# A change to a kernel

A Trainium2 kernel in raw Bass. Each change is traced through the code before it is run; then its result is given, and at the end why.

## The inputs

From the reference program:

~~~python
kernel_name = 'mk_gnn_preln_d1_gnn_r32_4bff94'
_drawn_inputs = setup_inputs
def setup_inputs(seed: int=0):
    np.random.seed(seed)
    _w = jnp.asarray
    def _rec_inputs():
        import jax
        import jax.numpy as jnp
        _gk = jax.random.key(seed)
        x = -1.686e-05 + 1 * jax.random.normal(jax.random.fold_in(_gk, 1), (3125, 160), jnp.float32)
        _s = jax.random.randint(jax.random.fold_in(_gk, 2), (25000,), 0, 3125, jnp.int32)
        _d = jax.random.randint(jax.random.fold_in(_gk, 3), (25000,), 0, 3125, jnp.int32)
        _loop = jnp.arange(3125, dtype=jnp.int32)
        src = jnp.concatenate([_s, _d, _loop])
        dst = jnp.concatenate([_d, _s, _loop])
        _o = jnp.argsort(dst, stable=True)
        src = src[_o]
        dst = dst[_o]
        edge_attr_4 = -0.000107899 + 1.00008 * jax.random.normal(jax.random.fold_in(_gk, 11), (53125, 4), jnp.float32)
        edge_attr_8 = jax.random.uniform(jax.random.fold_in(_gk, 12), (53125, 8), jnp.float32, 0.0, 1)
        return (x, src, dst, edge_attr_4, edge_attr_8)
    x, src, dst, edge_attr_4, edge_attr_8 = _rec_inputs()
    def _L0_gnn_setup():
        import jax, jax.numpy as jnp
        import numpy as np
        N = 50000
        E = 25000
        MUL0 = 64
        MUL1 = 32
        NB = 8
        HID = 64
        WNUM = MUL0 + MUL0 + MUL1 + MUL1
        D_IN = MUL0 + 3 * MUL1
        AVG_DEG = E / N
        key = jax.random.key(seed)
        ks = jax.random.split(key, 16)
        p = lambda i, s: jax.random.normal(ks[i], s, jnp.float32)
        return {'node_features': p(0, (N, D_IN)), 'edge_sh': p(1, (E, 4)), 'edge_embed': jax.random.uniform(ks[2], (E, NB), jnp.float32), 'W1_s': p(3, (MUL0, MUL0)), 'W1_v': p(4, (MUL1, MUL1)), 'fc_w1': p(5, (NB, HID)), 'fc_b1': jnp.zeros((HID,), jnp.float32), 'fc_w2': p(6, (HID, WNUM)) * 0.1, 'fc_b2': jnp.zeros((WNUM,), jnp.float32), 'W2_s': p(7, (96, 96)), 'W2_v': p(8, (96, MUL1)), 'Wsc_s': p(9, (MUL0, 96)), 'Wsc_v': p(10, (MUL1, MUL1)), 'edge_index': jax.random.randint(ks[11], (2, E), 0, N)}
    _L0_gnn_all = _L0_gnn_setup()
    _L0_gnn_in = {k: v for k, v in _L0_gnn_all.items() if k in ('W1_s', 'W1_v', 'fc_w1', 'fc_b1', 'fc_w2', 'fc_b2', 'W2_s', 'W2_v', 'Wsc_s', 'Wsc_v')}
    del _L0_gnn_all
    return {'x': x, 'src': src, 'dst': dst, 'edge_attr_4': edge_attr_4, 'edge_attr_8': edge_attr_8, 'L0_gnn_W1_s': _L0_gnn_in['W1_s'], 'L0_gnn_W1_v': _L0_gnn_in['W1_v'], 'L0_gnn_fc_w1': _L0_gnn_in['fc_w1'], 'L0_gnn_fc_b1': _L0_gnn_in['fc_b1'], 'L0_gnn_fc_w2': _L0_gnn_in['fc_w2'], 'L0_gnn_fc_b2': _L0_gnn_in['fc_b2'], 'L0_gnn_W2_s': _L0_gnn_in['W2_s'], 'L0_gnn_W2_v': _L0_gnn_in['W2_v'], 'L0_gnn_Wsc_s': _L0_gnn_in['Wsc_s'], 'L0_gnn_Wsc_v': _L0_gnn_in['Wsc_v']}
def setup_inputs(seed=0):
    import zlib
    import numpy as np
    out = dict(_drawn_inputs(seed))
    spreads = {'L0_gnn_fc_b1': (0.0, 0.1), 'L0_gnn_fc_b2': (0.0, 0.1)}
    factors = {}
    for name, (base, spread) in spreads.items():
        noise = np.random.default_rng([zlib.crc32(name.encode()), seed]).standard_normal(out[name].shape)
        drawn = base * np.exp(spread * noise) if base else spread * noise
        out[name] = jnp.asarray(drawn.astype(out[name].dtype))
    for name, factor in factors.items():
        out[name] = (out[name] * factor).astype(out[name].dtype)
    return out
~~~

## The kernel

This version passes the check below. Parts that the changes do not touch are left out, as marked.

~~~python
from contextlib import ExitStack
import concourse.bass as bass
from concourse import mybir
F32 = mybir.dt.float32
I32 = mybir.dt.int32
ALU = mybir.AluOpType
ACT = mybir.ActivationFunctionType
AX = mybir.AxisListType
N = 3125
E = 53125
D = 160
S0, V0, NC = 64, 32, 3
VD = V0 * NC
NB, HID, WN = 8, 64, 192
TE = 128
QT = 4
NQ = -(-E // (TE * QT))
NT = NQ * QT
EP = NT * TE
SLOTS = 4
NI = NQ // SLOTS
WIN = 12
AC = 4
NTN = 125
NN = N // NTN
WIDE = 112
G = 5
NG = NN // G
LEAD = 3
EPS = 1e-5
ZEROS, ZERO_DMA = 2048, 8192
WARM_NODES = 17
MINB_AT = 20
PC = 320
RAW_FROM = 2
NR = NI - RAW_FROM
RG = 6
HEAD_RAW = 2
assert NR % RG == 0
assert NI * SLOTS == NQ and NN * NTN == N and NG * G == NN and NI - LEAD == NN - 2
def build(nc, x, src_t, dst_t, dst_q, sh_t, emb_t, w1s, w1v, fc1, fb1, fc2, fb2, w2s, w2v, wscs, wscv, out):
    ctx = ExitStack()
    with ctx:
        def sb(name, shape, dt=F32):
            return ctx.enter_context(nc.sbuf_tensor(name, shape, dt))
        def sem(name):
            return ctx.enter_context(nc.semaphore(name))
# ... lines 48 to 65 left out
        sh_sb = sb("sh_sb", [128, NT + QT, 4])
        iota = sb("iota", [128, WIN])
        M = sb("M", [128, QT, WIN])
        S = sb("S", [128, 2, QT, WIN, 4])
        base = sb("base", [1, NT])
        base_i = sb("base_i", [1, NT], I32)
        widest_i = sb("widest_i", [1, 1], I32)
        agg = sb("agg", [128, (N + WIN) * AC])
        ps = ctx.enter_context(nc.psum_tensor("ps", [128, 8, 512], F32))
# ... lines 75 to 81 left out
        raw_mean = sb("raw_mean", [128, NR])
        raw_rstd = sb("raw_rstd", [128, NR])
        table = nc.dram_tensor("table", [N, D], F32, kind="Internal").ap()
        agg_v = agg[:, 0:N * AC].rearrange("p (n c) -> p n c", c=AC)
        xv = x.rearrange("(t p) d -> p t d", p=NTN)
        tablev = table.rearrange("(t p) d -> p t d", p=NTN)
        def vec(ap):
            return ap.rearrange("p (m c) -> p c m", c=NC)
        tmp = ctx.enter_context(ExitStack())
        def sbt(name, shape, dt=F32):
            return tmp.enter_context(nc.sbuf_tensor(name, shape, dt))
# ... lines 93 to 137 left out
        TABLE_IN = 32 * len(stores)
        def hT_ps(t):
            return ps[0:VD, t % 4, 0:2 * NTN].rearrange("p (a n) -> p a n", a=2)
# ... lines 141 to 145 left out
        with nc.Block() as block:
            @block.sync
            def _(sp):
                sp.dma_start(src_sb[:, :], src_t).then_inc(s_src, 16)
                for g in range(NG):
                    for lo, hi in ((0, WIDE), (WIDE, NTN)):
                        sp.dma_start(x_sb[lo:hi, g * G:g * G + G, :], xv[lo:hi, g * G:g * G + G, :]).then_inc(s_x[g], 16)
                sp.dma_start(dq[:, :, :], dst_q).then_inc(s_dq, 16)
                sp.dma_start(dst_sb[:, :], dst_t).then_inc(s_idx, 16)
                sp.dma_start(sh_sb[:, :, :], sh_t).then_inc(s_idx, 16)
                sp.wait_ge(s_agg, 1)
                for lo in range(0, ZERO_DMA, ZEROS):
                    sp.dma_start(agg[:, lo:lo + ZEROS], zeros[:, :]).then_inc(s_clear, 16)
                sp.wait_ge(s_oz, 1)
                for dst, w in other_loads:
                    sp.dma_start(dst, w).then_inc(s_wo, 16)
                for t0, t1, pairs in stores:
                    sp.wait_ge(s_sb, pairs)
                    for lo, hi in ((0, WIDE), (WIDE, NTN)):
                        sp.dma_start(tablev[lo:hi, t0:t1, :], prod[lo:hi, t0:t1, :]).then_inc(s_tabw, 16)
            @block.gpsimd
            def _(pool):
                nc.gpsimd.memset(ident[:, :], 0.0).then_inc(s_ident, 1)
                pool.wait_ge(s_ident, 1)
                nc.gpsimd.affine_select(out=ident[:, :], in_=ident[:, :], compare_op=ALU.not_equal, fill=1.0, base=0,
                                        pattern=[[-1, 128]], channel_multiplier=1).then_inc(s_ident, 1)
                nc.gpsimd.iota(qrow[:, :], pattern=[[0, 1]], base=0, channel_multiplier=NTN,
                               allow_small_or_imprecise_dtypes=True).then_inc(s_iota, 1)
                nc.gpsimd.memset(fc1_sb[:, :], 0.0)
                nc.gpsimd.memset(fc2_sb[:, :, :], 0.0)
                nc.gpsimd.memset(wo_s[:, :], 0.0).then_inc(s_oz, 1)
                nc.gpsimd.memset(dstrel[:, NT:], 0.0)
                nc.gpsimd.iota(iota[:, :], pattern=[[1, WIN]], base=0, channel_multiplier=0,
                               allow_small_or_imprecise_dtypes=True).then_inc(s_iota, 1)
                nc.gpsimd.memset(zeros[:, :], 0.0).then_inc(s_agg, 1)
                pool.wait_ge(s_src, 16)
                for r in range(NR):
                    t = (RAW_FROM + r) * SLOTS * QT + SLOTS * QT - 1
                    nc.gpsimd.indirect_dma_start(
                        raw[:, r, :], None, x,
                        bass.IndirectOffsetOnAxis(ap=src_sb[:, t:t + 1], axis=0)).then_inc(s_raw[r // RG], 16)
                pool.wait_ge(s_iota, 2)
                pool.wait_ge(s_agg, 1)
                pool.wait_ge(s_clear, 16 * (ZERO_DMA // ZEROS))
# ... lines 190 to 206 left out
                def products(k):
                    t1 = min(2 * k + 2, NN)
                    act.wait_ge(s_prod, t1)
                    nc.scalar.copy(prod[:, 2 * k:t1, :], pair_ps(k)[:, 0:t1 - 2 * k, :]).then_inc(s_sb, 1)
# ... lines 211 to 342 left out
            def _(pe):
# ... lines 344 to 347 left out
                for t in range(NN + 2):
# ... lines 349 to 360 left out
                    if t >= 2:
# ... lines 362 to 368 left out
                        nc.tensor.matmul(prod_ps(u)[:, S0:S0 + 128], hT[:, u, 1, :], w_tab[:, :],
                                         start=True, stop=True).then_inc(s_prod, 1)
                nc.tensor.transpose(most_ps, most[:, :], ident[0:NQ, 0:NQ]).then_inc(s_row, 1)
        tmp.close()
        gath = sb("gath", [128, SLOTS, QT, D])
        P = sb("P", [128, 2, QT, PC])
        hr = sb("hr", [128, D])
        hrT = sb("hrT", [VD, 2, TE])
        aggT = sb("aggT", [128, AC, NTN])
# ... lines 378 to 380 left out
        res = [sb(f"res{k}", [NTN, D]) for k in range(3)]
        p_emb = [sem(f"p_emb{u}") for u in range(SLOTS)]
        p_gath = [sem(f"p_gath{u}") for u in range(SLOTS)]
        p_last = [sem(f"p_last{j}") for j in range(QT)]
        p_hidps, p_hid, p_w, p_prod, p_S, p_out, p_agg, p_win = (
            sem("p_" + n) for n in ("hidps", "hid", "w", "prod", "S", "out", "agg", "win"))
        p_rstat, p_rmv, p_rstd, p_rinv, p_rsub, p_rh = (
            sem("p_" + n) for n in ("rstat", "rmv", "rstd", "rinv", "rsub", "rh"))
        p_prime, p_seed, p_M = (sem("p_" + n) for n in ("prime", "seed", "M"))
        n_cols, n_ps, n_act, n_xh, n_gate, n_res, n_out = (
            sem("n_" + n) for n in ("cols", "ps", "act", "xh", "gate", "res", "out"))
        pass_sems = p_emb + p_gath + p_last + [p_rstat, p_rmv, p_rstd, p_rinv, p_rsub, p_rh, p_prime, p_seed, p_M, p_hidps, p_hid, p_w, p_prod, p_S, p_out, p_agg, p_win,
                                      n_cols, n_ps, n_act, n_xh, n_gate, n_res, n_out]
        hid_ps = ps[:, 0, 0:2 * TE]
        rawT_ps = ps[0:VD, 0, 2 * TE:4 * TE].rearrange("p (a n) -> p a n", a=2)
        raw_ps = ps[:, 0, 2 * TE:2 * TE + D]
        def landed(i, u):
            whole = (i + 1) * (16 * QT)
            if u < SLOTS - 1 or isinstance(i, int) and i < RAW_FROM:
                return whole
            return i * (16 * QT - 16) + 16 * (QT + RAW_FROM - 1)
        def w_ps(u):
            return ps[:, 2 + 2 * (u % 2):4 + 2 * (u % 2), :].rearrange("p b (j w) -> p (b j) w", j=2)
        def out_ps(q):
            bank = 0 if isinstance(q, int) and q == NQ - 2 else 6
            return ps[:, bank, 0:QT * WIN * AC].rearrange("p (j n c) -> p j n c", j=QT, c=AC)
        def last_ps(j):
            lo = WIN * AC * (j % 2) * (j < 2)
            return ps[:, (2, 2, 3, 6)[j], lo:lo + WIN * AC].rearrange("p (n c) -> p n c", c=AC)
        o_ps = [ps[0:NTN, 7, 0:WN], ps[0:NTN, 7, 0:WN], ps[0:NTN, 1, 0:WN]]
        def of(t):
            return 0 if not isinstance(t, int) or t < NN - 2 else t - (NN - 3)
        end = nc.values_load(widest_i[0:1, 0:1], min_val=1, max_val=N + WIN,
                             skip_runtime_bounds_check_because="dst lies in [0, N)")
        def passes():
            with nc.Block() as block:
                @block.sync
                def _(sp):
                    def step(i, u):
                        q = i * SLOTS + u
                        if not (isinstance(i, int) and i == 0):
                            sp.wait_ge(p_hidps, q - SLOTS + 1)
                        sp.dma_start(emb[0:2 * NB, u, :], emb_t[:, bass.ds(q * 2 * TE, 2 * TE)]).then_inc(p_emb[u], 16)
                    def store(t):
                        sp.wait_ge(n_res, t + 1)
                        sp.dma_start(out[bass.ds(t * NTN, NTN), :], res[of(t)][:, :]).then_inc(n_out, 16)
                    for i in range(LEAD + 1):
                        for u in range(SLOTS):
                            step(i, u)
                    with sp.Fori(LEAD + 1, NI) as i:
                        for u in range(SLOTS):
                            step(i, u)
                            if u == 1:
                                store(i - LEAD - 1)
                    store(NN - 3)
                    store(NN - 2)
                    sp.wait_ge(n_res, NN)
                    sp.dma_start(out[N - NTN:N - NTN + WIDE, :], res[2][0:WIDE, :]).then_inc(n_out, 16)
                    sp.wait_ge(n_out, 16 * NN + 16)
                @block.gpsimd
                def _(pool):
                    pool.wait_ge(s_tabw, TABLE_IN)
                    for q in range(NQ):
                        u = q % SLOTS
                        if q >= SLOTS:
                            pool.wait_ge(p_prod, q - SLOTS + 1)
                        raw_tile = u == SLOTS - 1 and q // SLOTS >= RAW_FROM
                        for j in range(QT - raw_tile):
                            t = q * QT + j
                            arrived = p_gath[u] if q < NQ - 1 else p_last[j]
                            nc.gpsimd.indirect_dma_start(
                                gath[:, u, j, :], None, table,
                                bass.IndirectOffsetOnAxis(ap=src_sb[:, t:t + 1], axis=0)).then_inc(arrived, 16)
                    for u in range(SLOTS):
                        pool.wait_ge(p_gath[u], landed(NI - 1 - u // (SLOTS - 1), u))
                    for j in range(QT - 1):
                        pool.wait_ge(p_last[j], 16)
                @block.scalar
                def _(act):
                    def node_columns(t, added):
                        act.wait_ge(p_agg, added)
                        if not (isinstance(t, int) and t == 0):
                            act.wait_ge(n_ps, t)
                        nc.scalar.copy(aggT[:, :, :], agg[:, bass.ds(t * (NTN * AC), NTN * AC)].rearrange(
                            "p (n c) -> p c n", c=AC))
                        nc.scalar.copy(hTt.rearrange("p a n -> p (a n)"),
                                       hT_flat[:, bass.ds(t * (2 * NTN), 2 * NTN)]).then_inc(n_cols, 1)
                    def node_tile(t):
                        k = of(t)
                        act.wait_ge(n_ps, t + 1)
                        if not (isinstance(t, int) and (t == 0 or k)):
                            act.wait_ge(n_out, t * 16)
                        nc.scalar.activation(gates[k][:, :], o_ps[k][:, S0:96], ACT.Silu)
                        nc.scalar.activation(res[k][:, 0:S0], o_ps[k][:, 0:S0], ACT.Silu).then_inc(n_act, 1)
                    def step(i, u, tile=None):
                        q = i * SLOTS + u
                        act.wait_ge(p_hidps, q + 1)
                        if not (isinstance(i, int) and q < 2):
                            act.wait_ge(p_w, q - 1)
                        ins = nc.scalar.activation(hid[:, u % 2, :, :].rearrange("p g e -> p (g e)"), hid_ps, ACT.Silu,
                                                   bias=fb1_sb[:, 0:1])
                        with_raw = not (isinstance(i, int) and i < RAW_FROM)
                        if with_raw and u == 1:
                            ins = nc.scalar.copy(hrT[:, :, :], rawT_ps)
                        if with_raw and u == 2:
                            act.wait_ge(p_prod, q - 2)
                            ins = nc.scalar.copy(gath[:, SLOTS - 1, QT - 1, :], raw_ps)
                        ins.then_inc(p_hid, 1)
                        if isinstance(i, int) and i == 0 and u < 2:
                            act.wait_ge(p_prime, 2 * u + 2)
                        else:
                            act.wait_ge(p_prod, q - 1)
                        nc.scalar.copy(w_ps(u)[:, :, 0:WN],
                                       fb2_sb[:, :].unsqueeze(1).broadcast_to([128, QT, WN])).then_inc(p_seed, 1)
                        if tile is not None and u == 0:
                            node_columns(tile, q * QT - 2 * QT)
                        if tile is not None and u == 1:
                            node_tile(tile)
                    def raw_std(g):
                        act.wait_ge(p_rmv, g - HEAD_RAW + 1)
                        sl = slice(g * RG, g * RG + RG)
                        nc.scalar.activation(raw_rstd[:, sl], raw_mv[:, sl, 1], ACT.Sqrt,
                                             bias=eps[:, 0:1]).then_inc(p_rstd, 1)
                    for i in range(LEAD + 1):
                        for u in range(SLOTS):
                            step(i, u, i - LEAD if i >= LEAD else None)
                        if i == 0:
                            for g in range(HEAD_RAW, NR // RG):
                                raw_std(g)
                    with act.Fori(LEAD + 1, NI) as i:
                        for u in range(SLOTS):
                            step(i, u, i - LEAD)
                    node_columns(NN - 2, (NQ - 2) * QT)
                    node_tile(NN - 2)
                    node_tile(NN - 1)
                    act.wait_ge(n_res, NN)
                    act.dma_start(out[N - NTN + WIDE:N, :], res[2][WIDE:NTN, :]).then_inc(n_out, 16)
                @block.vector
                def _(dve):
                    nc.vector.tensor_scalar_add(dstrel[:, 0:NT], dstrel[:, 0:NT], -float(WIN))
                    nc.vector.tensor_scalar(base[:, :], base[:, :], float(WIN), float(N - 1),
                                            ALU.add, ALU.min).then_inc(p_win, 1)
                    dve.wait_ge(p_win, 1)
                    nc.vector.tensor_scalar_mul(base_i[:, :], base[:, :], float(AC)).then_inc(p_win, 1)
                    dve.wait_ge(p_win, 2)
                    def matches(q):
                        t = q * QT
                        if not (isinstance(q, int) and q == 0):
                            dve.wait_ge(p_S, q)
                        nc.vector.tensor_tensor(M[:, :, :], iota[:, :].unsqueeze(1).broadcast_to([128, QT, WIN]),
                                                dstrel[:, bass.ds(t, QT)].unsqueeze(2).broadcast_to([128, QT, WIN]),
                                                ALU.is_equal).then_inc(p_M, 1)
                    def selectors(q, u):
                        dve.wait_ge(p_M, q + 1)
                        nc.vector.tensor_tensor(
                            S[:, u % 2, :, :, :], M[:, :, :].unsqueeze(3).broadcast_to([128, QT, WIN, 4]),
                            sh_sb[:, bass.ds(q * QT, QT), :].unsqueeze(2).broadcast_to([128, QT, WIN, 4]),
                            ALU.mult).then_inc(p_S, 1)
                    def products(i, q, u):
                        dve.wait_ge(p_gath[u], landed(i, u))
                        dve.wait_ge(p_w, q + 1)
                        w, g, pu = w_ps(u), gath[:, u, :, :], P[:, u % 2, :, :]
                        nc.vector.tensor_tensor(pu[:, :, 0:128].rearrange("p j (a m) -> p j a m", a=2),
                                                w[:, :, 0:128].rearrange("p j (a m) -> p j a m", a=2),
                                                g[:, :, 0:S0].unsqueeze(2).broadcast_to([128, QT, 2, S0]), ALU.mult)
                        for a in range(2):
                            lo = 128 + V0 * a
                            ins = nc.vector.tensor_tensor(
                                pu[:, :, 128:PC].rearrange("p j (c a m) -> p j c a m", c=NC, a=2)[:, :, :, a, :],
                                w[:, :, lo:lo + V0].unsqueeze(2).broadcast_to([128, QT, NC, V0]),
                                g[:, :, S0:D].rearrange("p j (c m) -> p j c m", c=NC), ALU.mult)
                        ins.then_inc(p_prod, 1)
                    def last_products(j):
                        u = SLOTS - 1
                        if j < QT - 1:
                            dve.wait_ge(p_last[j], 16)
                        dve.wait_ge(p_w, NQ)
                        w, g, pj = w_ps(u)[:, j, :], gath[:, u, j, :], P[:, u % 2, j, :]
                        nc.vector.tensor_tensor(
                            pj[:, 0:128].rearrange("p (a m) -> p a m", a=2),
                            w[:, 0:128].rearrange("p (a m) -> p a m", a=2),
                            g[:, 0:S0].unsqueeze(1).broadcast_to([128, 2, S0]), ALU.mult)
                        nc.vector.tensor_tensor(
                            pj[:, 128:PC].rearrange("p (c a m) -> p c a m", c=NC, a=2),
                            w[:, 128:WN].rearrange("p (a m) -> p a m", a=2).unsqueeze(1).broadcast_to([128, NC, 2, V0]),
                            g[:, S0:D].rearrange("p (c m) -> p c m", c=NC).unsqueeze(2).broadcast_to([128, NC, 2, V0]),
                            ALU.mult).then_inc(p_prod, 1)
                    def columns(q):
                        return nc.values_load_multi_w_load_instructions(
                            base_i[0:1, bass.ds(q * QT, QT)], engines=[mybir.EngineType.DVE], min_val=0,
                            max_val=(N - 1) * AC, skip_runtime_bounds_check_because="base is clamped to [0, N)")[1]
                    def add_windows(q, u, cols, more=True):
                        dve.wait_ge(p_out, q + 1)
                        for j in range(QT):
                            if more and j == 0:
                                matches(q + 2)
                            if more and j == 1:
                                selectors(q + 2, u)
                            if not (isinstance(q, int) and q == 0 and j == 0):
                                dve.wait_ge(p_agg, q * QT + j)
                            a = agg[:, bass.ds(cols[j], WIN * AC)]
                            nc.vector.tensor_tensor(a, out_ps(q)[:, j, :, :].rearrange("p n c -> p (n c)"), a,
                                                    ALU.add).then_inc(p_agg, 1)
                    def last_add(j, col):
                        dve.wait_ge(p_out, NQ + max(j, 1))
                        dve.wait_ge(p_agg, NT - QT + j)
                        a = agg[:, bass.ds(col, WIN * AC)]
                        nc.vector.tensor_tensor(a, last_ps(j).rearrange("p n c -> p (n c)"), a, ALU.add).then_inc(p_agg, 1)
                    def with_input(t):
                        if not (isinstance(t, int) and (t == 0 or of(t))):
                            dve.wait_ge(n_res, t)
                        nc.vector.scalar_tensor_tensor(xh[of(t)][:, :], z_flat[:, bass.ds(t * D, D)], 0.0,
                                                       x_flat[:, bass.ds(t * D, D)], ALU.max, ALU.add).then_inc(n_xh, 1)
                    def gated(t):
                        dve.wait_ge(n_act, t + 1)
                        g = gates[of(t)][:, :].unsqueeze(1).broadcast_to([NTN, NC, V0])
                        v = o_ps[of(t)][:, 96:192].rearrange("p (c m) -> p c m", c=NC)
                        nc.vector.tensor_tensor(vec(res[of(t)][:, S0:D]), v, g, ALU.mult).then_inc(n_gate, 1)
                    def residual(t):
                        dve.wait_ge(n_xh, t + 1)
                        dve.wait_ge(n_gate, t + 1)
                        r = res[of(t)][:, :]
                        nc.vector.tensor_tensor(r, r, xh[of(t)][:, :], ALU.add).then_inc(n_res, 1)
                    def raw_moments(g):
                        dve.wait_ge(s_raw[g], 16 * RG)
# ... lines 606 to 617 left out
                    def raw_rows(i):
                        r = i - RAW_FROM
                        nc.vector.tensor_tensor(hr[:, :], raw_flat[:, bass.ds(r * D, D)],
                                                raw_mean[:, bass.ds(r, 1)].broadcast_to([128, D]),
                                                ALU.subtract).then_inc(p_rsub, 1)
                        dve.wait_ge(p_rsub, r + 1)
                        nc.vector.scalar_tensor_tensor(hr[:, :], hr[:, :], 0.0,
                                                       raw_rstd[:, bass.ds(r, 1)].broadcast_to([128, D]),
                                                       ALU.max, ALU.mult).then_inc(p_rh, 1)
                    def step(i, u, tile=None):
                        q = i * SLOTS + u
                        if isinstance(i, int) and q < 2:
                            matches(q)
                            selectors(q, u)
                        else:
                            cols = columns(q - 2)
                            if tile is not None and u == 0:
                                dve.wait_ge(n_cols, tile + 1)
                            add_windows(q - 2, u, cols)
                        if isinstance(i, int) and q == NQ - 1:
                            return last(tile)
                        products(i, q, u)
                        if tile is not None:
                            if u == 1:
                                with_input(tile)
                            if u == 2:
                                gated(tile)
                        if u == 2 and not (isinstance(i, int) and (i < RAW_FROM - 1 or i == NI - 1)):
                            if not (isinstance(i, int) and i < RAW_FROM):
                                dve.wait_ge(p_hidps, q)
                            raw_rows(i + 1)
                        if tile is not None:
                            if u == 3:
                                residual(tile)
                    def last(tile):
                        residual(tile)
                        last_products(0)
                        with_input(NN - 2)
                        last_products(1)
                        with_input(NN - 1)
                        cols, rest = columns(NQ - 2), columns(NQ - 1)
                        dve.wait_ge(n_cols, NN - 1)
                        add_windows(NQ - 2, SLOTS - 2, cols, more=False)
                        last_products(2)
                        last_products(3)
                        for j in range(QT):
                            last_add(j, rest[j])
                        gated(NN - 2)
                        residual(NN - 2)
                        gated(NN - 1)
                        residual(NN - 1)
# ... lines 669 to 675 left out
                    with dve.Fori(LEAD + 1, NI - 1) as i:
                        for u in range(SLOTS):
                            step(i, u, i - LEAD)
                    for u in range(SLOTS):
                        step(NI - 1, u, NI - 1 - LEAD)
                    dve.wait_ge(p_agg, NT)
                @block.tensor
                def _(pe):
                    def prime(bank):
                        nc.tensor.matmul(ps[:, bank, 0:256 + WN], x_flat[:, 0:128], x_flat[:, 0:256 + WN],
                                         start=True, stop=True).then_inc(p_prime, 1)
                    def hidden(i, q, u):
                        with_raw = not (isinstance(i, int) and i < RAW_FROM)
                        if with_raw and u == 1:
                            pe.wait_ge(p_rh, i - RAW_FROM + 1)
                        pe.wait_ge(p_emb[u], (i + 1) * 16)
                        if not (isinstance(q, int) and q < 1):
                            pe.wait_ge(p_hid, q)
                        ins = nc.tensor.matmul(hid_ps, fc1_sb[:, :], emb[:, u, :], start=True, stop=True)
                        if with_raw and u == 1:
                            nc.tensor.transpose(rawT_ps[0:S0, 0, :], hr[:, 0:S0], ident[:, :])
                            ins = nc.tensor.transpose(rawT_ps[:, 1, :], hr[:, S0:D], ident[:, :])
                        if with_raw and u == 2:
                            nc.tensor.matmul(raw_ps[:, 0:S0], hrT[0:S0, 0, :], w_s[0:S0, 0:S0], start=True, stop=True)
                            ins = nc.tensor.matmul(raw_ps[:, S0:D], hrT[:, 1, :], w_tab[:, 0:VD], start=True, stop=True)
                        ins.then_inc(p_hidps, 1)
                    def weights(q, u):
                        pe.wait_ge(p_hid, q + 1)
                        pe.wait_ge(p_seed, q + 1)
                        for g in range(2):
                            ins = nc.tensor.matmul(w_ps(u)[:, 2 * g:2 * g + 2, 0:WN], hid[:, u % 2, g, :], fc2_sb[:, :, :],
                                                   start=False, stop=True, skip_group_check=True)
                        ins.then_inc(p_w, 1)
                    def scatter_tile(pj, sj, oj):
                        nc.tensor.matmul(oj[0:64, :, 0:3], pj[:, 64:128], sj[:, :, 1:4], start=True, stop=True)
                        nc.tensor.matmul(oj[0:64, :, 3], pj[:, 0:64], sj[:, :, 0], start=True, stop=True)
                        for c in range(NC):
                            lo = 128 + 64 * c
                            ins = nc.tensor.matmul(oj[64:128, :, c:4:3 - c], pj[:, lo:lo + 64], sj[:, :, 0:2 + c:1 + c],
                                                   start=(c == 0), stop=(c == NC - 1), skip_group_check=True)
                        return ins
                    def scatter(q, u):
                        pe.wait_ge(p_prod, q + 1)
                        pe.wait_ge(p_S, q + 1)
                        if isinstance(q, int) and q == NQ - 2:
                            pe.wait_ge(p_hid, NQ)
                        elif not (isinstance(q, int) and q < 1):
                            pe.wait_ge(p_agg, q * QT)
                        for j in range(QT):
                            ins = scatter_tile(P[:, u % 2, j, :], S[:, u % 2, j, :, :], out_ps(q)[:, j, :, :])
                        ins.then_inc(p_out, 1)
                    def last_scatter(j):
                        u = SLOTS - 1
                        pe.wait_ge(p_prod, NQ + j)
                        if j == 0:
                            pe.wait_ge(p_S, NQ)
                        if j == 3:
                            pe.wait_ge(p_agg, NT - 2 * QT)
                        scatter_tile(P[:, u % 2, j, :], S[:, u % 2, j, :, :], last_ps(j)).then_inc(p_out, 1)
                    def own_part(o, h0, h1):
                        nc.tensor.matmul(o[:, 0:96], h0, w_s[:, S0:], start=True, stop=False, skip_group_check=True)
                        nc.tensor.matmul(o[:, 96:192], h1, w_own.rearrange("p c k -> p (c k)"),
                                         start=False, stop=False, skip_group_check=True)
                    def sums_part(o, sums):
                        nc.tensor.matmul(o[:, 0:96], sums[3], wo_s[:, :], start=False, stop=False, skip_group_check=True)
                        for k in range(NC):
                            ins = nc.tensor.matmul(o[:, 96 + V0 * k:96 + V0 * (k + 1)], sums[k][0:VD, :], wo_v[:, :],
                                                   start=False, stop=(k == NC - 1), skip_group_check=True)
                        ins.then_inc(n_ps, 1)
                    def node_tile(t):
                        pe.wait_ge(n_cols, t + 1)
                        if not (isinstance(t, int) and t == 0):
                            pe.wait_ge(n_gate, t)
                        own_part(o_ps[0], hTt[:, 0, :], hTt[:, 1, :])
                        sums_part(o_ps[0], [aggT[:, k, :] for k in range(AC)])
                    def step(i, u, tile=None):
                        q = i * SLOTS + u
                        first = isinstance(i, int) and i == 0
                        hidden(i, q, u)
                        if not (first and u < 1):
                            weights(q - 1, u - 1)
                        if not (first and u < 2):
                            scatter(q - 2, u)
                        if tile is not None and u == 1:
                            node_tile(tile)
# ... lines 761 to 763 left out
                                prime(2 + 2 * u)
                                prime(3 + 2 * u)
                            step(i, u, i - LEAD if i >= LEAD else None)
                    with pe.Fori(LEAD + 1, NI) as i:
                        for u in range(SLOTS):
                            step(i, u, i - LEAD)
                    weights(NQ - 1, SLOTS - 1)
                    scatter(NQ - 2, 0)
                    own_part(o_ps[2], hT[:, NN - 1, 0, :], hT[:, NN - 1, 1, :])
                    last_scatter(0)
                    last_scatter(1)
                    node_tile(NN - 2)
                    last_scatter(2)
                    last_scatter(3)
                    pe.wait_ge(p_agg, NT)
                    sums_part(o_ps[2], [agg_v[:, N - NTN:N, k] for k in range(AC)])
            nums = [s.num for s in pass_sems]
            assert max(nums) - min(nums) + 1 == len(nums)
            nc.gpsimd.dma_reset(range(min(nums), max(nums) + 1))
            nc.gpsimd.sem_clear(range(min(nums), max(nums) + 1))
            nc.all_engine_barrier()
        with nc.Fori(0, end, WIN):
            passes()
def kernel(**inputs):
    import numpy as np
# ... lines 789 to 813 left out
    aps = [nc.dram_tensor(k, v.shape, mybir.dt.from_np(v.dtype), kind="ExternalInput").ap() for k, v in arrays.items()]
    o = nc.dram_tensor("out", (N, D), F32, kind="ExternalOutput").ap()
# ... lines 816 to 819 left out
~~~

## The check

Each version is built for the chip and then run in the instruction-level simulator with its race detector on. The run must end, and the outputs must be finite and agree with the reference within bounds. A version can fail by a data race, a semaphore race, a deadlock, NaN or inf, wrong values, a read of memory that it has not written, or a refusal by the build. The simulator fills memory that was never written with NaN and refuses most reads of bytes that still belong to an earlier tile. The race detector takes semaphore waits and drains, with what follows from them, as order. Queue order serves between TensorE's matmuls and transposes, except in the row-tile case below; on another engine it does not order a compute instruction's write after an earlier compute instruction's read, whatever the distance. It also counts as data races, when nothing orders them, two engines on one PSUM bank and 32-partition quadrant, reads included; two matmuls from different row tiles of one tiling mode into one bank and quadrant; and two Pool instructions in which different Q7 cores both read or both write the same 16 partitions, the cores being counted from each operand's start partition. A wait on an engine's compute instruction covers its earlier compute instructions. Most reads of SBUF or PSUM bytes last written under another tensor's name are refused, padding included.

## Change 1, to the kernel above

~~~diff
--- before.py
+++ after.py
@@ -66,7 +66,7 @@
         sh_sb = sb("sh_sb", [128, NT + QT, 4])
         iota = sb("iota", [128, WIN])
         M = sb("M", [128, QT, WIN])
-        S = sb("S", [128, 2, QT, WIN, 4])
+        S = sb("S", [128, 2, QT, 4, WIN])
         base = sb("base", [1, NT])
         base_i = sb("base_i", [1, NT], I32)
         widest_i = sb("widest_i", [1, 1], I32)
@@ -82,7 +82,7 @@
         raw_mean = sb("raw_mean", [128, NR])
         raw_rstd = sb("raw_rstd", [128, NR])
         table = nc.dram_tensor("table", [N, D], F32, kind="Internal").ap()
-        agg_v = agg[:, 0:N * AC].rearrange("p (n c) -> p n c", c=AC)
+        agg_v = agg.rearrange("p (c n) -> p c n", c=AC)
         xv = x.rearrange("(t p) d -> p t d", p=NTN)
         tablev = table.rearrange("(t p) d -> p t d", p=NTN)
         def vec(ap):
@@ -382,6 +382,8 @@
         p_emb = [sem(f"p_emb{u}") for u in range(SLOTS)]
         p_gath = [sem(f"p_gath{u}") for u in range(SLOTS)]
         p_last = [sem(f"p_last{j}") for j in range(QT)]
+        p_half = [sem(f"p_half{h}") for h in range(2)]
+        p_lastS, p_clear = sem("p_lastS"), sem("p_clear")
         p_hidps, p_hid, p_w, p_prod, p_S, p_out, p_agg, p_win = (
             sem("p_" + n) for n in ("hidps", "hid", "w", "prod", "S", "out", "agg", "win"))
         p_rstat, p_rmv, p_rstd, p_rinv, p_rsub, p_rh = (
@@ -389,7 +391,8 @@
         p_prime, p_seed, p_M = (sem("p_" + n) for n in ("prime", "seed", "M"))
         n_cols, n_ps, n_act, n_xh, n_gate, n_res, n_out = (
             sem("n_" + n) for n in ("cols", "ps", "act", "xh", "gate", "res", "out"))
-        pass_sems = p_emb + p_gath + p_last + [p_rstat, p_rmv, p_rstd, p_rinv, p_rsub, p_rh, p_prime, p_seed, p_M, p_hidps, p_hid, p_w, p_prod, p_S, p_out, p_agg, p_win,
+        n_last = sem("n_last")
+        pass_sems = p_emb + p_gath + p_last + p_half + [p_lastS, p_clear, p_rstat, p_rmv, p_rstd, p_rinv, p_rsub, p_rh, p_prime, p_seed, p_M, p_hidps, p_hid, p_w, p_prod, p_S, p_out, p_agg, p_win,
                                       n_cols, n_ps, n_act, n_xh, n_gate, n_res, n_out]
         hid_ps = ps[:, 0, 0:2 * TE]
         rawT_ps = ps[0:VD, 0, 2 * TE:4 * TE].rearrange("p (a n) -> p a n", a=2)
@@ -403,10 +406,10 @@
             return ps[:, 2 + 2 * (u % 2):4 + 2 * (u % 2), :].rearrange("p b (j w) -> p (b j) w", j=2)
         def out_ps(q):
             bank = 0 if isinstance(q, int) and q == NQ - 2 else 6
-            return ps[:, bank, 0:QT * WIN * AC].rearrange("p (j n c) -> p j n c", j=QT, c=AC)
-        def last_ps(j):
-            lo = WIN * AC * (j % 2) * (j < 2)
-            return ps[:, (2, 2, 3, 6)[j], lo:lo + WIN * AC].rearrange("p (n c) -> p n c", c=AC)
+            return ps[:, bank, 0:QT * WIN * AC].rearrange("p (j c n) -> p j c n", j=QT, c=AC)
+        def last_ps(k):
+            lo = WIN * AC * (k % 2) * (k < 2)
+            return ps[:, (2, 2, 3, 6)[k], lo:lo + WIN * AC].rearrange("p (c n) -> p c n", c=AC)
         o_ps = [ps[0:NTN, 7, 0:WN], ps[0:NTN, 7, 0:WN], ps[0:NTN, 1, 0:WN]]
         def of(t):
             return 0 if not isinstance(t, int) or t < NN - 2 else t - (NN - 3)
@@ -435,8 +438,9 @@
                     store(NN - 3)
                     store(NN - 2)
                     sp.wait_ge(n_res, NN)
-                    sp.dma_start(out[N - NTN:N - NTN + WIDE, :], res[2][0:WIDE, :]).then_inc(n_out, 16)
-                    sp.wait_ge(n_out, 16 * NN + 16)
+                    sp.wait_ge(p_clear, 1)
+                    sp.dma_start(out[N - NTN:N - NTN + WIDE, :], res[2][0:WIDE, :]).then_inc(n_last, 16)
+                    sp.wait_ge(n_out, 16 * (NN - 1))
                 @block.gpsimd
                 def _(pool):
                     pool.wait_ge(s_tabw, TABLE_IN)
@@ -447,12 +451,22 @@
                         raw_tile = u == SLOTS - 1 and q // SLOTS >= RAW_FROM
                         for j in range(QT - raw_tile):
                             t = q * QT + j
-                            arrived = p_gath[u] if q < NQ - 1 else p_last[j]
+                            arrived = p_gath[u] if q < NQ - 2 else p_half[j // 2] if q == NQ - 2 else p_last[j]
                             nc.gpsimd.indirect_dma_start(
                                 gath[:, u, j, :], None, table,
                                 bass.IndirectOffsetOnAxis(ap=src_sb[:, t:t + 1], axis=0)).then_inc(arrived, 16)
+                    t = (NQ - 1) * QT
+                    pool.wait_ge(p_out, NQ - 2)
+                    pool.wait_ge(p_M, NQ)
+                    nc.gpsimd.tensor_tensor(
+                        S[:, (SLOTS - 1) % 2, :, :, :], M[:, :, :].unsqueeze(2).broadcast_to([128, QT, 4, WIN]),
+                        sh_sb[:, t:t + QT, :].unsqueeze(3).broadcast_to([128, QT, 4, WIN]), ALU.mult).then_inc(p_lastS, 1)
                     for u in range(SLOTS):
-                        pool.wait_ge(p_gath[u], landed(NI - 1 - u // (SLOTS - 1), u))
+                        pool.wait_ge(p_gath[u], landed(NI - 1 - u // (SLOTS - 2), u))
+                    for h in range(2):
+                        pool.wait_ge(p_half[h], 32)
+                    nc.gpsimd.dma_reset(range(n_last.num, n_last.num + 1))
+                    nc.gpsimd.sem_clear(n_last).then_inc(p_clear, 1)
                     for j in range(QT - 1):
                         pool.wait_ge(p_last[j], 16)
                 @block.scalar
@@ -461,8 +475,7 @@
                         act.wait_ge(p_agg, added)
                         if not (isinstance(t, int) and t == 0):
                             act.wait_ge(n_ps, t)
-                        nc.scalar.copy(aggT[:, :, :], agg[:, bass.ds(t * (NTN * AC), NTN * AC)].rearrange(
-                            "p (n c) -> p c n", c=AC))
+                        nc.scalar.copy(aggT[:, :, :], agg_v[:, :, bass.ds(t * NTN, NTN)])
                         nc.scalar.copy(hTt.rearrange("p a n -> p (a n)"),
                                        hT_flat[:, bass.ds(t * (2 * NTN), 2 * NTN)]).then_inc(n_cols, 1)
                     def node_tile(t):
@@ -514,14 +527,15 @@
                     node_tile(NN - 2)
                     node_tile(NN - 1)
                     act.wait_ge(n_res, NN)
-                    act.dma_start(out[N - NTN + WIDE:N, :], res[2][WIDE:NTN, :]).then_inc(n_out, 16)
+                    act.wait_ge(p_clear, 1)
+                    act.dma_start(out[N - NTN + WIDE:N, :], res[2][WIDE:NTN, :]).then_inc(n_last, 16)
                 @block.vector
                 def _(dve):
                     nc.vector.tensor_scalar_add(dstrel[:, 0:NT], dstrel[:, 0:NT], -float(WIN))
                     nc.vector.tensor_scalar(base[:, :], base[:, :], float(WIN), float(N - 1),
                                             ALU.add, ALU.min).then_inc(p_win, 1)
                     dve.wait_ge(p_win, 1)
-                    nc.vector.tensor_scalar_mul(base_i[:, :], base[:, :], float(AC)).then_inc(p_win, 1)
+                    nc.vector.tensor_copy(base_i[:, :], base[:, :]).then_inc(p_win, 1)
                     dve.wait_ge(p_win, 2)
                     def matches(q):
                         t = q * QT
@@ -533,8 +547,8 @@
                     def selectors(q, u):
                         dve.wait_ge(p_M, q + 1)
                         nc.vector.tensor_tensor(
-                            S[:, u % 2, :, :, :], M[:, :, :].unsqueeze(3).broadcast_to([128, QT, WIN, 4]),
-                            sh_sb[:, bass.ds(q * QT, QT), :].unsqueeze(2).broadcast_to([128, QT, WIN, 4]),
+                            S[:, u % 2, :, :, :], M[:, :, :].unsqueeze(2).broadcast_to([128, QT, 4, WIN]),
+                            sh_sb[:, bass.ds(q * QT, QT), :].unsqueeze(3).broadcast_to([128, QT, 4, WIN]),
                             ALU.mult).then_inc(p_S, 1)
                     def products(i, q, u):
                         dve.wait_ge(p_gath[u], landed(i, u))
@@ -550,6 +564,23 @@
                                 w[:, :, lo:lo + V0].unsqueeze(2).broadcast_to([128, QT, NC, V0]),
                                 g[:, :, S0:D].rearrange("p j (c m) -> p j c m", c=NC), ALU.mult)
                         ins.then_inc(p_prod, 1)
+                    def half_products(h):
+                        u = SLOTS - 2
+                        dve.wait_ge(p_half[h], 32)
+                        dve.wait_ge(p_w, NQ - 1)
+                        sl = slice(2 * h, 2 * h + 2)
+                        w, g, pu = w_ps(u)[:, sl, :], gath[:, u, sl, :], P[:, u % 2, sl, :]
+                        nc.vector.tensor_tensor(pu[:, :, 0:128].rearrange("p j (a m) -> p j a m", a=2),
+                                                w[:, :, 0:128].rearrange("p j (a m) -> p j a m", a=2),
+                                                g[:, :, 0:S0].unsqueeze(2).broadcast_to([128, 2, 2, S0]), ALU.mult)
+                        for a in range(2):
+                            lo = 128 + V0 * a
+                            ins = nc.vector.tensor_tensor(
+                                pu[:, :, 128:PC].rearrange("p j (c a m) -> p j c a m", c=NC, a=2)[:, :, :, a, :],
+                                w[:, :, lo:lo + V0].unsqueeze(2).broadcast_to([128, 2, NC, V0]),
+                                g[:, :, S0:D].rearrange("p j (c m) -> p j c m", c=NC), ALU.mult)
+                        if h == 1:
+                            ins.then_inc(p_prod, 1)
                     def last_products(j):
                         u = SLOTS - 1
                         if j < QT - 1:
@@ -568,7 +599,7 @@
                     def columns(q):
                         return nc.values_load_multi_w_load_instructions(
                             base_i[0:1, bass.ds(q * QT, QT)], engines=[mybir.EngineType.DVE], min_val=0,
-                            max_val=(N - 1) * AC, skip_runtime_bounds_check_because="base is clamped to [0, N)")[1]
+                            max_val=N - 1, skip_runtime_bounds_check_because="base is clamped to [0, N)")[1]
                     def add_windows(q, u, cols, more=True):
                         dve.wait_ge(p_out, q + 1)
                         for j in range(QT):
@@ -578,14 +609,13 @@
                                 selectors(q + 2, u)
                             if not (isinstance(q, int) and q == 0 and j == 0):
                                 dve.wait_ge(p_agg, q * QT + j)
-                            a = agg[:, bass.ds(cols[j], WIN * AC)]
-                            nc.vector.tensor_tensor(a, out_ps(q)[:, j, :, :].rearrange("p n c -> p (n c)"), a,
-                                                    ALU.add).then_inc(p_agg, 1)
-                    def last_add(j, col):
-                        dve.wait_ge(p_out, NQ + max(j, 1))
-                        dve.wait_ge(p_agg, NT - QT + j)
-                        a = agg[:, bass.ds(col, WIN * AC)]
-                        nc.vector.tensor_tensor(a, last_ps(j).rearrange("p n c -> p (n c)"), a, ALU.add).then_inc(p_agg, 1)
+                            a = agg_v[:, :, bass.ds(cols[j], WIN)]
+                            nc.vector.tensor_tensor(a, out_ps(q)[:, j, :, :], a, ALU.add).then_inc(p_agg, 1)
+                    def last_add(k, col):
+                        dve.wait_ge(p_out, NQ + max(k, 1))
+                        dve.wait_ge(p_agg, NT - QT + k)
+                        a = agg_v[:, :, bass.ds(col, WIN)]
+                        nc.vector.tensor_tensor(a, last_ps(k), a, ALU.add).then_inc(p_agg, 1)
                     def with_input(t):
                         if not (isinstance(t, int) and (t == 0 or of(t))):
                             dve.wait_ge(n_res, t)
@@ -634,8 +664,6 @@
                             if tile is not None and u == 0:
                                 dve.wait_ge(n_cols, tile + 1)
                             add_windows(q - 2, u, cols)
-                        if isinstance(i, int) and q == NQ - 1:
-                            return last(tile)
                         products(i, q, u)
                         if tile is not None:
                             if u == 1:
@@ -649,19 +677,27 @@
                         if tile is not None:
                             if u == 3:
                                 residual(tile)
-                    def last(tile):
-                        residual(tile)
+                    def last_groups(tile):
+                        cols = columns(NQ - 4)
+                        add_windows(NQ - 4, SLOTS - 2, cols)
+                        matches(NQ - 1)
+                        with_input(NN - 2)
+                        half_products(0)
+                        with_input(NN - 1)
+                        half_products(1)
+                        gated(tile)
+                        last_products(QT - 1)
                         last_products(0)
-                        with_input(NN - 2)
+                        cols = columns(NQ - 3)
+                        add_windows(NQ - 3, SLOTS - 1, cols, more=False)
                         last_products(1)
-                        with_input(NN - 1)
                         cols, rest = columns(NQ - 2), columns(NQ - 1)
                         dve.wait_ge(n_cols, NN - 1)
                         add_windows(NQ - 2, SLOTS - 2, cols, more=False)
                         last_products(2)
-                        last_products(3)
-                        for j in range(QT):
-                            last_add(j, rest[j])
+                        for k in range(QT):
+                            last_add(k, rest[k - 1])
+                        residual(tile)
                         gated(NN - 2)
                         residual(NN - 2)
                         gated(NN - 1)
@@ -676,8 +712,9 @@
                     with dve.Fori(LEAD + 1, NI - 1) as i:
                         for u in range(SLOTS):
                             step(i, u, i - LEAD)
-                    for u in range(SLOTS):
+                    for u in range(SLOTS - 2):
                         step(NI - 1, u, NI - 1 - LEAD)
+                    last_groups(NI - 1 - LEAD)
                     dve.wait_ge(p_agg, NT)
                 @block.tensor
                 def _(pe):
@@ -707,11 +744,11 @@
                                                    start=False, stop=True, skip_group_check=True)
                         ins.then_inc(p_w, 1)
                     def scatter_tile(pj, sj, oj):
-                        nc.tensor.matmul(oj[0:64, :, 0:3], pj[:, 64:128], sj[:, :, 1:4], start=True, stop=True)
-                        nc.tensor.matmul(oj[0:64, :, 3], pj[:, 0:64], sj[:, :, 0], start=True, stop=True)
+                        nc.tensor.matmul(oj[0:64, 0:3, :], pj[:, 64:128], sj[:, 1:4, :], start=True, stop=True)
+                        nc.tensor.matmul(oj[0:64, 3, :], pj[:, 0:64], sj[:, 0, :], start=True, stop=True)
                         for c in range(NC):
                             lo = 128 + 64 * c
-                            ins = nc.tensor.matmul(oj[64:128, :, c:4:3 - c], pj[:, lo:lo + 64], sj[:, :, 0:2 + c:1 + c],
+                            ins = nc.tensor.matmul(oj[64:128, c:4:3 - c, :], pj[:, lo:lo + 64], sj[:, 0:2 + c:1 + c, :],
                                                    start=(c == 0), stop=(c == NC - 1), skip_group_check=True)
                         return ins
                     def scatter(q, u):
@@ -724,14 +761,14 @@
                         for j in range(QT):
                             ins = scatter_tile(P[:, u % 2, j, :], S[:, u % 2, j, :, :], out_ps(q)[:, j, :, :])
                         ins.then_inc(p_out, 1)
-                    def last_scatter(j):
-                        u = SLOTS - 1
-                        pe.wait_ge(p_prod, NQ + j)
-                        if j == 0:
-                            pe.wait_ge(p_S, NQ)
-                        if j == 3:
+                    def last_scatter(k):
+                        u, j = SLOTS - 1, (QT - 1 + k) % QT
+                        pe.wait_ge(p_prod, NQ + k)
+                        if k == 0:
+                            pe.wait_ge(p_lastS, 1)
+                        if k == 3:
                             pe.wait_ge(p_agg, NT - 2 * QT)
-                        scatter_tile(P[:, u % 2, j, :], S[:, u % 2, j, :, :], last_ps(j)).then_inc(p_out, 1)
+                        scatter_tile(P[:, u % 2, j, :], S[:, u % 2, j, :, :], last_ps(k)).then_inc(p_out, 1)
                     def own_part(o, h0, h1):
                         nc.tensor.matmul(o[:, 0:96], h0, w_s[:, S0:], start=True, stop=False, skip_group_check=True)
                         nc.tensor.matmul(o[:, 96:192], h1, w_own.rearrange("p c k -> p (c k)"),
@@ -764,24 +801,28 @@
                                 prime(2 + 2 * u)
                                 prime(3 + 2 * u)
                             step(i, u, i - LEAD if i >= LEAD else None)
-                    with pe.Fori(LEAD + 1, NI) as i:
+                    with pe.Fori(LEAD + 1, NI - 1) as i:
                         for u in range(SLOTS):
                             step(i, u, i - LEAD)
+                    for u in range(SLOTS - 1):
+                        step(NI - 1, u, NI - 1 - LEAD)
+                    hidden(NI - 1, NQ - 1, SLOTS - 1)
+                    weights(NQ - 2, SLOTS - 2)
                     weights(NQ - 1, SLOTS - 1)
+                    scatter(NQ - 3, SLOTS - 1)
                     scatter(NQ - 2, 0)
                     own_part(o_ps[2], hT[:, NN - 1, 0, :], hT[:, NN - 1, 1, :])
-                    last_scatter(0)
-                    last_scatter(1)
+                    for k in range(QT):
+                        last_scatter(k)
                     node_tile(NN - 2)
-                    last_scatter(2)
-                    last_scatter(3)
                     pe.wait_ge(p_agg, NT)
-                    sums_part(o_ps[2], [agg_v[:, N - NTN:N, k] for k in range(AC)])
+                    sums_part(o_ps[2], [agg_v[:, k, N - NTN:N] for k in range(AC)])
             nums = [s.num for s in pass_sems]
             assert max(nums) - min(nums) + 1 == len(nums)
             nc.gpsimd.dma_reset(range(min(nums), max(nums) + 1))
             nc.gpsimd.sem_clear(range(min(nums), max(nums) + 1))
             nc.all_engine_barrier()
+            nc.sync.wait_ge(n_last, 32)
         with nc.Fori(0, end, WIN):
             passes()
 def kernel(**inputs):
~~~

### Trace

1. Hunks in order.
- `S` becomes `[128, 2, QT, 4, WIN]`; `agg_v` becomes "p (c n)" over all of `agg`.
- New semaphores `p_half[0..1]`, `p_lastS`, `p_clear` join `pass_sems`; `n_last` stays outside it.
- `out_ps` and `last_ps` become component-major; banks stay 6 or 0, and 2, 2, 3, 6.
- sync: the last store counts on `n_last` after `p_clear`.
- Pool: group 102's gathers count on `p_half`. Pool builds the last `S` itself, with new final waits and a clear of `n_last`.
- ACT: `aggT` copies from `agg_v`; its last store uses `n_last`.
- DVE: `base_i` is no longer scaled; `selectors`, `add_windows` and `last_add` take the new layout. `half_products` is new, and `last` becomes `last_groups` in a new order.
- PE: `scatter_tile` takes the new layout, `last_scatter` takes tiles in order 3, 0, 1, 2, and the last iteration is unrolled.
- After the barrier, sync waits for `n_last` 32.

2. Constants: NQ = 104, NT = 416, NI = 26, NN = 25, NR = 24. The last iteration is i = 25, with q = 100..103 and tile 22.

3. Layout. Does every user of `agg` agree? `agg` has 3137*4 = 12548 columns, so n = 3137. A window starts at most at 3124 and ends at 3136, inside. `max_val=N - 1` matches the unscaled `base_i`. ACT takes `agg_v[:, :, bass.ds(t * NTN, NTN)]` as [128, 4, 125], the shape of `aggT`. The last PE reads are `agg_v[:, k, 3000:3125]`. Zeroing beyond column 8192 is in left-out lines.

4. `scatter_tile`: for c = 0 the output rows are 0, 3 and the selector rows 0, 1; for c = 1 they are 1, 3 and 0, 2; for c = 2, 2, 3 and 0, 3. These pairs are the old ones with axes swapped. Row 3 is overwritten once and then added to, because only c = 0 has `start`. The Trainium skill's PSUM page says `first_mm` clears bits and not data, so finished windows of the same bank keep their values.

5. Gather counts. `p_gath[2]` now ends at i = 24: `landed(24, 2)` = 1600 = 25*64. `p_gath[3]`: 24*48 + 80 = 1232, and the gathers give 2*64 + 23*48 = 1232. Each `p_half` receives two gathers, 32. All match.

6. `n_out`: stores 0..21 in the loop, then 22 and 23, make 24*16 = `16 * (NN - 1)`. Is the `n_last` clear ordered before its increments? Both last stores wait for `p_clear` 1, which the clear raises. In a second pass the clear follows `p_out` 102, which needs `emb` loads that sync issues after its wait for 32. That closes it.

7. The Pool product. `S[:, 1]` was last read by scatter(101); `pool.wait_ge(p_out, NQ - 2)` is 102, which scatter(101) raises. `M` comes with `p_M` 104, from `matches(103)`, which itself waits for `p_S` 103. Operands are SBUF only, legal for Pool. `last_scatter(0)` waits for `p_lastS`. So `S` is safe.

8. `p_prod` counts: products(101) gives 102, `half_products(1)` 103, then `last_products` 3, 0, 1, 2 give 104..107. `last_scatter(k)` waits for 104 + k and takes j = 3, 0, 1, 2, the same order. `rest[k - 1]` gives columns 3, 0, 1, 2. Consistent.

9. Deadlock at the tail? PE: hidden(103), weights(102), weights(103), scatter(101), scatter(102), `last_scatter` 0..3. weights(103) needs seed 104, which waits for `p_prod` 102, given by products(101) already. `half_products` needs `p_w` 103; its gathers need `p_prod` 99. add_windows(101) needs `p_out` 102, from scatter(101), which needs `p_agg` 404 from add_windows(100). `n_cols` 24 needs `p_agg` 408 and `n_ps` 23, both earlier. `last_scatter(3)` needs 408. The chain runs on.

10. PSUM. Banks 2 and 3 are rewritten by `last_scatter(0)` only after `p_prod` 104, past `half_products`. `last_add(0)` waits for `p_out` 105, so both windows of bank 2 are finished. Bank 6 waits for `p_agg` 408, bank 0 for `p_hid` 104. No pair of engines is left open there.

11. `P` has two buffers, so what frees each half? For group 102, `half_products` writes `P[:, 0]`, last read by scatter(100). add_windows(100) comes before it on DVE and waits for `p_out` 101. Safe.

12. For group 103, `last_products(QT - 1)` writes `P[:, 1, 3, :]` and `last_products(0)` writes `P[:, 1, 0, :]`. The earlier reader is `scatter(NQ - 3, SLOTS - 1)`, that is scatter(101), which reads `P[:, 1, j, :]` for j = 0..3 and raises `p_out` to 102. The DVE wait for 102 is in `add_windows(NQ - 3, ...)`, and that call now stands after both writes. In the old `step`, add_windows(101) ran before `last` began.

13. Could another DVE wait before the writes cover scatter(101)?
- add_windows(100): `p_out` 101, one group short.
- `matches(103)`: `p_S` 103, raised by DVE itself.
- `half_products`: `p_half`, from gathers that needed only `p_prod` 99; and `p_w` 103.
- `gated(22)`: `n_act` 23, from `n_ps` 23, raised by PE in step(25, 1), before scatter(100).
- `last_products(3)`: only `p_w` 104. It is raised by `weights(NQ - 1, SLOTS - 1)`, which PE issues directly before scatter(101), so it covers nothing later.
- `last_products(0)`: also `p_last[0]`. That gather waits for `p_prod` 100 and is issued before the Pool wait on `p_out` 102.
- `with_input(23)` and `with_input(24)`: no `n_res` wait, since `of` gives 1 and 2.
None reaches scatter(101).

14. So DVE writes tiles 3 and 0 of `P[:, 1]` with no order after PE's reads of group 101. Once weights(103) is complete both engines are free to proceed, and scatter(101) still has 20 matmuls to run, tile 3 last. The Trainium skill's overview page says the engines run in parallel and synchronize only through semaphores; no semaphore stands here. `last_products(1)` and `(2)` come after add_windows(101) and are safe.

15. Remaining: `residual(22)` moves to the end. `res[0]` is stored after `n_res` 23, and the later tiles use `res[1]` and `res[2]`. `raw_rows(25)` is done at i = 24, so `p_rh` 24 is met. Tile 3's raw row reaches `last_products(3)` through `p_hid` and `p_w`. These close.

16. Weighing: layout, counts, banks and liveness hold in the printed lines. One fault stands, the write of `P[:, 1]` in the tail ahead of the wait on `p_out` 102. No semaphore path orders it on any schedule, so the race detector should report it whatever the timing. The forecast is a data race in SBUF between `last_products` on DVE and scatter(101) on PE.

Verdict before the run: it fails with a data race (chance of passing: 4 in 100).

### Result

The version failed with a data race.

~~~text
RaceCondition: Single-core race (core 0)
WRITE(P) without proper synchronization with prior op READ(P) which is PE instruction #2690, but this WRITE is only synchronized with PE instructions through #2689.
Prior Instruction I-4330 :  PE Matmult wait:S[p_agg]>=404 out=[dt.float32@ps_set+3072:[[4096, 64], [1, 36]]] in=[dt.float32@S_set+204:[[384, 128], [1, 36]], dt.float32@P_set+1344:[[2560, 128], [1, 64]]] start_tensor_calc=True stop_tensor_calc=True tile_size=(128, 64) tile_position=(0, 0) 
Current Instruction I-3462 : DVE TensorTensor wait:S[p_w]>=104 out=[dt.float32@P_set+1280:[[2560, 128], [1, 128]]] in=[dt.float32@ps_set+2048:[[4096, 128], [1, 128]], dt.float32@gath_set+1920:[[2560, 128], [0, 2], [1, 64]]] op=AluOpType.mult 
~~~

## Trying a fix

Steps 12 to 14 found this. The DVE write at P+1280, waiting p_w 104, is `last_products(0)`; the PE read at P+1344, waiting p_agg 404, is scatter(101), tile 0. One `p_out` 102 wait before `last_products(QT - 1)` covers tiles 3 and 0 and keeps the new order.

~~~diff
--- before.py
+++ after.py
@@ -687,4 +687,5 @@
                         half_products(1)
                         gated(tile)
+                        dve.wait_ge(p_out, NQ - 2)
                         last_products(QT - 1)
                         last_products(0)
~~~

scatter(101) raises `p_out` to 102 on its last matmul, so all reads of `P[:, 1]` precede both early writes. The wait can be met: scatter(101) needs `p_prod` 102, `p_S` 102 and `p_agg` 404, all raised earlier on DVE, and weights(103) needs a seed released by `p_prod` 102. No count changes. The remaining risk is a second fault hidden behind this one, in the `n_last` clear or the left-out zeroing of `agg`. Chance of passing: 86 in 100.

The patched version passed the check.

The run confirms that the patched version passes in the simulator; it was not run on a chip. The added line cures the fault: it is the missing wait, with no more order than the two early writes need. It gives up the overlap of `last_products(QT - 1)` and `last_products(0)` with scatter(101). Moving `columns(NQ - 3)` and `add_windows(NQ - 3, ...)` before both calls would supply the same wait.

## Why change 1 failed

The deciding rule is the check's: between two engines only semaphore waits and drains, with what follows from them, count as order, and a wait on an engine's compute instruction covers that instruction and its earlier compute instructions, not later ones. Before the change, `step` ran add_windows(101), with its wait for `p_out` 102, before it called `last`.

A chip could be harmed too: the Trainium skill's overview page says engines synchronize only through semaphores, so group 101's scatter could read group 103's products. No run on a chip is shown.

The trace in hindsight. The verdict before the run was right. Steps 12 to 14 decided it: the writes to `P[:, 1]`, the search for any wait reaching scatter(101), and the finding that `p_w` 104 stops one scatter short. One clause of step 10 is false: `last_scatter(0)` writes bank 2 only, and bank 3 is rewritten by `last_scatter(2)`, after `p_prod` 106; the step's conclusion still holds. Step 3 left the zeroing of `agg` beyond column 8192 to unprinted lines.

The run of the patched version settles, for the simulator and the passes it ran, the doubts of steps 3 to 8, 10, 11 and 15 on layout, counts, `n_last`, Pool's `S` and PSUM banks, since those lines stand unchanged there. It bears out step 9's liveness as well, in the same PE and DVE order with one wait added. Step 14 also named tile 3, which the message does not report; the added wait covers it.

To carry over. When calls in an unrolled tail are reordered so that products run before an earlier group's add, find, for each half of a double buffer, the wait that covers its last PE reader. Check whether the semaphore still waited on is raised before or after that reader in PE order.
